# A change to a kernel

A Trainium2 kernel in raw Bass. Each change is traced through the code before it is run; then its result is given, and at the end why.

## The inputs

The reference program's inputs, by name, type and shape:

~~~text
L0_attn_x: float32 [4, 1024, 128]
L0_attn_W_in: float32 [256, 128]
L0_attn_W_state: float32 [128, 128]
L0_attn_W_dt: float32 [128, 128]
L0_attn_b_dt: float32 [128]
L0_attn_A_log: float32 [128]
L0_attn_W_C: float32 [128, 128]
L0_attn_D: float32 [128]
L0_attn_W_out: float32 [128, 128]
L0_ffn_gate_w: float32 [128, 8]
L0_ffn_gate_b: float32 [8]
L0_ffn_w1: float32 [8, 128, 512]
L0_ffn_b1: float32 [8, 512]
L0_ffn_w2: float32 [8, 512, 128]
L0_ffn_b2: float32 [8, 128]
L0_ffn_ln_g: float32 [128]
L0_ffn_ln_b: float32 [128]
L1_attn_xw: float32 [128]
L1_attn_rW: float32 [128, 128]
L1_attn_kW: float32 [128, 128]
L1_attn_vW: float32 [128, 128]
L1_attn_gW: float32 [128, 128]
L1_attn_r_la: float32 [64, 128]
L1_attn_r_lb: float32 [128, 64]
L1_attn_r_ll: float32 [128]
L1_attn_k_la: float32 [64, 128]
L1_attn_k_lb: float32 [128, 64]
L1_attn_k_ll: float32 [128]
L1_attn_v_la: float32 [64, 128]
L1_attn_v_lb: float32 [128, 64]
L1_attn_v_ll: float32 [128]
L1_attn_g_la: float32 [64, 128]
L1_attn_g_lb: float32 [128, 64]
L1_attn_g_ll: float32 [128]
L1_attn_d_la: float32 [64, 128]
L1_attn_d_lb: float32 [128, 64]
L1_attn_d_ll: float32 [128]
L1_attn_ln_w: float32 [8]
L1_attn_ln_b: float32 [8]
L1_attn_oW: float32 [128, 128]
L1_attn_init_state: float32 [16, 8, 8]
L1_attn_u: float32 [128]
L1_ffn_wg: float32 [8, 128]
L1_ffn_w1: float32 [8, 256, 128]
L1_ffn_w3: float32 [8, 256, 128]
L1_ffn_w2: float32 [8, 128, 256]
~~~

## The kernel

This version passes the check below. Parts that the changes do not touch are left out, as marked.

~~~python
from contextlib import ExitStack
import concourse.bass as bass
from concourse import mybir
F32 = mybir.dt.float32
F32R = mybir.dt.float32r
I32 = mybir.dt.int32
AX = mybir.AxisListType
ALU = mybir.AluOpType
ACT = mybir.ActivationFunctionType
P = 128
D = 128
NB, SEQ = 4, 1024
TOK = NB * SEQ
TILE = 512
SUB = TILE // P
NT = TOK // TILE
PAIRS = NT // 2
E = 8
FF = 512
FI = 256
WIDE = FF + FF // P
assert 2 * FI == FF
HEADS, HD = 16, 8
LORA = 64
# ... lines 25 to 30 left out
GROUPS = TOK // P
# ... lines 32 to 45 left out
VECTORS = ["L0_attn_b_dt", "L0_attn_A_log", "L0_attn_D", "L1_attn_xw", "L1_attn_r_ll", "L1_attn_k_ll",
           "L1_attn_v_ll", "L1_attn_g_ll", "L1_attn_d_ll", "L1_attn_u"]
COL = {n: i for i, n in enumerate(VECTORS)}
COL_WG = len(VECTORS)
COL_LNW = COL_WG + E
COL_LNB = COL_LNW + 1
COLS = COL_LNB + 1
# ... lines 53 to 58 stand in the diff
        self.eng, self.sem, self.before, self.held, self.n = eng, sem, before, held, 0
    def step(self, ins):
        ins.then_inc(self.sem, 1)
        self.n += 1
    def settle(self):
        self.eng.wait_ge(self.sem, self.before + self.n)
# ... lines 65 to 67 left out
class Layer:
# ... lines 69 to 71 left out
    def sb(self, name, shape, dt=F32):
        return self.ctx.enter_context(self.nc.sbuf_tensor(f"{self.name}_{name}", shape, dt))
    def bank(self, name):
        return self.ctx.enter_context(self.nc.psum_tensor(f"{self.name}_{name}", [P, TILE], F32))
# ... lines 76 to 87 left out
def clear(eng, res, slots_x, p, later):
# ... lines 89 to 91 left out
    eng.dma_start(slots_x[start * P:(start + n) * P, :].rearrange("(t p) d -> p t d", p=P),
                  res["zeros"][:, :, :].broadcast_to([P, n, D])).then_inc(later[f"slots_zeroed{p}"], 16)
def setup(nc, ins, x, res, ident, slots_x, later):
    with ExitStack() as ctx:
        L = Layer(nc, ctx, "setup")
# ... lines 97 to 102 left out
        def _(sp):
            tokens = ins["L0_attn_x"].rearrange("b (g p) d -> p (b g) d", p=P)
# ... lines 105 to 107 left out
            small(ident[:, :], ins["const_ident"])
            small(res["gate0"][:, :], ins["L0_ffn_gate_w"])
            small(res["gate_bias"][:, :], row(ins["L0_ffn_gate_b"]).broadcast_to([P, E]))
            small(res["before"][:, :], ins["const_before"])
            small(res["tile_start"][:, :], ins["const_tile_start"])
            small(res["post_g"][:, :], row(ins["L0_ffn_ln_g"]).broadcast_to([P, D]))
            small(res["post_b"][:, :], row(ins["L0_ffn_ln_b"]).broadcast_to([P, D]))
            sp.wait_ge(first_in, 16)
        @block.gpsimd
        def _(pool):
# ... lines 118 to 122 left out
            pool.memset(res["eps"][:, :], EPS)
# ... lines 124 to 127 left out
def first_loads(sp, ins, x, res, slots_x, later):
    tokens = ins["L0_attn_x"].rearrange("b (g p) d -> p (b g) d", p=P)
    first = PARTS_OF[("gelu",)][0][0]
    sp.dma_start(x[:, first:, :], tokens[:, first:, :]).then_inc(later["x_in"], 16)
    clear(sp, res, slots_x, 0, later)
    sp.dma_start(res["w1"][:, :, 0:FF], ins["L0_ffn_w1"].rearrange("e d f -> d e f")).then_inc(later["gelu_in"], 16)
    sp.dma_start(res["w1"][:, :, FF:WIDE], ins["b1_columns"]).then_inc(later["gelu_in"], 16)
    clear(sp, res, slots_x, 1, later)
# ... lines 136 to 142 stand in the diff
    loads = []
    def load(dst, src, sem="attention_in"):
        loads.append(lambda eng: eng.dma_start(dst, src).then_inc(later[sem], 16))
    load(block_diag[:, :], ins["const_block"])
    load(raw_sq[:, 0:2, :], ins["L0_attn_W_in"].rearrange("(a p) d -> p a d", p=P))
    for k, n in enumerate(("L0_attn_W_state", "L0_attn_W_dt", "L0_attn_W_C", "L0_attn_W_out", "L1_attn_rW",
                           "L1_attn_kW", "L1_attn_vW", "L1_attn_gW", "L1_attn_oW")):
        load(raw_sq[:, 2 + k, :], ins[n])
    for q in LORAS:
# ... lines 152 to 157 stand in the diff
             ins[n].rearrange("(a b j) -> a b j", a=1, b=1).broadcast_to([1, HEADS, HD]))
    for n in VECTORS:
        load(raw_cols[COL[n]:COL[n] + 1, :], row(ins[n]))
    load(raw_cols[COL_WG:COL_WG + E, :], ins["L1_ffn_wg"])
    assert len(loads) == ATTENTION_LOADS
    for first in range(0, E, E // QUARTERS):
        es, rows = slice(first, first + E // QUARTERS), slice(first * FI // P, (first + E // QUARTERS) * FI // P)
        for n, w in (("raw_s1", "L1_ffn_w1"), ("raw_s3", "L1_ffn_w3")):
            load(res[n][:, rows, :], ins[w][es].rearrange("e (c p) h -> p (e c) h", p=P), "swiglu_in")
        load(res["raw_s2"][:, es, :], ins["L1_ffn_w2"][es].rearrange("e h i -> h e i"), "swiglu_in")
    return loads
def attention_weights(nc, L, res, ident, block_diag, attention_in):
    raw_sq, raw_la, raw_lb = (res[n] for n in ("raw_sq", "raw_la", "raw_lb"))
    row_of_j = L.sb("row_of_j", [P, HD])
    t1, t2, t3 = (L.sb(n, [P, 1]) for n in ("t1", "t2", "t3"))
    weight_turned = L.sem("weight_turned")
    weight_copied = L.sem("weight_copied")
    acted, summed = L.sem("acted"), L.sem("summed")
# ... lines 176 to 183 stand in the diff
    def transposes(pe, banks):
        assert len(jobs) <= 4 * len(banks)
        pe.wait_ge(attention_in, 16 * ATTENTION_LOADS)
        for k, (src, _dst, rows, _cols) in enumerate(jobs):
            pe.transpose(place(banks, k), src, ident[0:rows, 0:rows]).then_inc(weight_turned, 1)
    def copies(act, banks):
        for k, (_src, dst, _rows, _cols) in enumerate(jobs):
            act.wait_ge(weight_turned, min((k // 4 + 1) * 4, len(jobs)))
            act.copy(dst, place(banks, k)).then_inc(weight_copied, 1)
    def rates(act):
# ... lines 194 to 198 left out
        act.activation(t3[:, :], t2[:, :], ACT.Ln, bias=1.0).then_inc(acted, 1)
        act.wait_ge(summed, 2)
        act.activation(res["floor"][:, :], res["neg_rate"][:, :], ACT.Exp, scale=DT_MAX).then_inc(acted, 1)
    def spreads(dve):
        dve.wait_ge(attention_in, 16 * ATTENTION_LOADS)
        dve.tensor_reduce(row_of_j[:, :], ident[:, :].rearrange("p (h j) -> p j h", j=HD), AX.X, ALU.add).then_inc(split, 1)
        dve.wait_ge(split, 1)
        for j in range(HD):
            dve.tensor_scalar(res["spread"][:, j, :], block_diag[:, :], row_of_j[:, j:j + 1], None, ALU.mult)
    def negated(dve):
        dve.wait_ge(acted, 3)
        dve.scalar_tensor_tensor(t1[:, :], a_log, 0.0, t3[:, :], ALU.max, ALU.add).then_inc(summed, 1)
        dve.wait_ge(summed, 1)
        dve.tensor_scalar(res["neg_rate"][:, :], t1[:, :], RATE_EPS, -1.0, ALU.add, ALU.mult).then_inc(summed, 1)
    def head_matrices(pool):
        pool.wait_ge(attention_in, 16 * ATTENTION_LOADS)
        pool.memset(res["sel"][:, :, :], 0.0).then_inc(misc, 1)
        pool.wait_ge(misc, 1)
        for j in range(HD):
            pool.tensor_copy(res["sel"][:, j, :].rearrange("p (h j) -> p h j", j=HD)[:, :, j],
                             block_diag[:, :].rearrange("p (h j) -> p h j", j=HD)[:, :, j]).then_inc(misc, 1)
# ... lines 220 to 225 stand in the diff
    PARTITIONS = PARTS_OF[kinds]
    NPARTS = PARTS * len(kinds)
    ALL = range(NPARTS)
    STAGE = [p // PARTS for p in ALL]
    KIND = [kinds[STAGE[p]] for p in ALL]
# ... lines 231 to 246 left out
    both, behind = len(kinds) > 1, PARTS
# ... lines 248 to 257 left out
    gate_of = {"gelu": res["gate0"][:, :], "swiglu": res["cols"][:, COL_WG:COL_WG + E]}
    base_of = {"gelu": res["e_temp"], "swiglu": res["e_one"]}
    with ExitStack() as ctx:
        L = Layer(nc, ctx, name)
        xn = L.sb("xn", [P, GROUPS, D])
        apart = res["raw_s2"][:, :, :].rearrange("p e f -> p (e f)").rearrange("p (g d) -> p g d", d=D)
        of = lambda t, first, p: t[:, first:first + PART_GROUPS[p], :]
        tokens = [of(xn, GROUP0[p], p) for p in range(PARTS)]
# ... lines 266 to 281 left out
        def by_part(n, shape, drawers, dt=F32, parts=ALL):
# ... lines 283 to 335 left out
        chain, held = L.sem("dve_chain"), L.sem("held")
# ... lines 337 to 350 left out
        out_ready, y_done = L.sem("out_ready"), L.sem("y_done")
# ... lines 352 to 357 left out
        shifted = L.sem("shifted")
# ... lines 359 to 387 left out
        def _(sp):
            table_of = {"gelu": res.get("w1"), "swiglu": res["s13"]}
            used_of = {"gelu": hid_ready, "swiglu": h_ready}
            def load(i, stage):
                at = i - ITER0[stage]
                sp.dma_start(xs[:, bass.ds((i & 1) * BODY, BODY), :],
                             slots_x[bass.ds(at * (BODY * P), BODY * P), :].rearrange("(j p) d -> p j d", p=P)).then_inc(loaded, 16)
# ... lines 395 to 452 left out
        def _(pe):
# ... lines 454 to 491 left out
            def second_products(s, j, e, kind):
                pe.wait_ge(hid_ready, s + (1 + BANKS))
                if j % SET == 0:
                    pe.wait_ge(y_done, s + SET)
# ... lines 496 to 500 left out
                last.then_inc(out_ready, 1)
# ... lines 502 to 524 left out
            pe.sem_inc(out_ready, RING)
# ... lines 526 to 567 left out
        def _(act):
            def copy_set(k, half):
                act.wait_ge(turned, k + 1)
                act.wait_ge(h_ready, k * SET + SET)
                act.copy(xsT[half][:, :, :], turn[:, 0:SET * P].rearrange("p (j d) -> p j d", j=SET)).then_inc(set_ready, 1)
            def nonlinear(s, j, kind):
                act.wait_ge(h_ready, s + 1 + 2 * SET)
                if kind == "gelu":
                    act.wait_ge(out_ready, s + 1)
                    for c in range(CH[kind]):
                        last = act.activation(hid[:, j % RING, c * P:(c + 1) * P], hb[j][:, c * P:(c + 1) * P], ACT.Gelu,
                                              bias=weights[:, j, FF + c:FF + c + 1])
# ... lines 580 to 582 left out
            def store(k, odd, stage):
                act.wait_ge(y_done, k * SET + 3 * SET)
# ... lines 585 to 593 left out
            def copy_tokens(p, q):
# ... lines 595 to 597 left out
                act.copy(xT[:, n % XT, :], early[p][q][:, :]).then_inc(xt_copied, 1)
# ... lines 599 to 666 left out
        def _(dve):
            ch = Steps(dve, chain, 0, held)
            def stats(p):
# ... lines 670 to 681 left out
                dve.tensor_scalar(group(ve, p), mv[:, COL0[p]:COL0[p] + PART_GROUPS[p], 1], EPS, None, ALU.add).then_inc(var_ready, 1)
# ... lines 683 to 689 left out
            def route(p):
# ... lines 691 to 702 left out
                dve.tensor_tensor(diff[p][:, :], top[p][:, :, 1], top[p][:, :, 0], ALU.subtract).then_inc(diff_ready, 1)
# ... lines 704 to 711 left out
            def gates(p):
# ... lines 713 to 731 left out
                dve.tensor_reduce(own[p][:, :, :], picked[p][:, :, :, :], AX.X, ALU.add).then_inc(gates_ready, 1)
            def places(p):
# ... lines 734 to 766 left out
                dve.tensor_scalar(index[p][:, :, :], place[p][:, :, :], -1.0, None, ALU.add).then_inc(index_ready, 1)
            def table(p):
# ... lines 769 to 781 left out
                for d in reversed(range(DIGITS - 1)):
                    to = packed[:, d % 2, lo:hi] if d else words[:, lo:hi]
                    ins = dve.scalar_tensor_tensor(to, so_far, float(E), digit(d), ALU.mult, ALU.add)
# ... lines 785 to 787 left out
                    else:
                        ins.then_inc(table_ready, 1)
                    so_far = to
            def multiply(s, j):
                dve.wait_ge(sil_ready, s + (1 - TILE0[kinds.index("swiglu") * PARTS]))
                dve.wait_ge(out_ready, s + 1)
                dve.tensor_tensor(hid[:, j % RING, 0:FI], sil[:, j, :], hb[j][:, FI:2 * FI], ALU.mult).then_inc(hid_ready, 1)
            def output(k, half, kk, es, kind):
                dve.wait_ge(out_ready, k * SET + SET + RING)
                dve.wait_ge(stored[half], kk * 16 + 16)
                if kind == "gelu":
                    for n in range(SET):
                        y, o = ys[half][:, n, :], ob[half][:, n * D:(n + 1) * D]
                        dve.tensor_tensor(y, o, res["bias"][:, bass.ds(es[n] * D, D)], ALU.add).then_inc(y_done, 1)
                else:
                    dve.tensor_copy(ys[half][:, :, :], ob[half][:, 0:SET * D].rearrange("p (j d) -> p j d", j=SET)).then_inc(y_done, SET)
# ... lines 804 to 824 left out
            def combine(p, q):
# ... lines 826 to 834 left out
                if KIND[p] == "swiglu":
                    xt = x[:, GROUP0[p] + q * SUB:GROUP0[p] + (q + 1) * SUB, :]
                    dve.scalar_tensor_tensor(xt, y[0][:, wide, :], 0.5, xt, ALU.mult, ALU.add).then_inc(combined, 1)
            def norm(p, q):
# ... lines 839 to 851 left out
                dve.tensor_scalar(ve2[p][:, wide], mv2[p][:, wide, 1], EPS, None, ALU.add).then_inc(var2, 1)
# ... lines 853 to 855 left out
            def finish(p, q):
# ... lines 857 to 862 left out
                dve.wait_ge(shifted, QUAD0[p] + q + 1)
# ... lines 864 to 867 left out
            dve.sem_inc(y_done, 2 * SET)
# ... lines 869 to 981 left out
        def _(pool):
# ... lines 983 to 989 left out
            def shift():
                xt = x[:, shifts.n * SUB:(shifts.n + 1) * SUB, :]
# ... lines 992 to 1119 left out
def state_space(nc, x, res, ident, swiglu_in):
    STEPS_OF_TIME = SEQ // TILE
# ... lines 1122 to 1124 left out
    with ExitStack() as ctx:
        L = Layer(nc, ctx, "ssm")
        per_batch = lambda n, shape=(P, TILE): [L.sb(f"{n}{b}", list(shape)) for b in range(NB)]
        xn = per_batch("xn", (P, SUB, D))
# ... lines 1129 to 1134 left out
        bank_a = [L.bank(f"bank_a{b}") for b in range(NB)]
        bank_b = [L.bank(f"bank_b{b}") for b in range(NB)]
# ... lines 1137 to 1139 left out
        (var_ready, rstd_ready, xn_ready, xt_ps, xt_ready, ug_ready, u_ready, tanh_done, sg_done, dt_ready, bt_ready,
         abs_done, exp_done, ln_done, max_done, dt_done, decay_done, scan_done, y_ready, gated, z_ready, out_ready,
         added, chain) = (L.sem(n) for n in names)
# ... lines 1143 to 1145 left out
        for half, raw in enumerate(("raw_s1", "raw_s3")):
# ... lines 1147 to 1155 left out
        def _(pe):
# ... lines 1157 to 1164 left out
            with pe.Fori(0, STEPS_OF_TIME) as k:
# ... lines 1166 to 1171 left out
                for b in range(NB):
                    pe.wait_ge(xt_ready, c + b + 1)
                    pe.matmul(bank_a[b][:, :], w("Wu"), xT[b][:, :], start=True, stop=True)
                    pe.wait_ge(added, c + b + 1)
                    pe.matmul(bank_b[b][:, :], w("Wgate"), xT[b][:, :], start=True, stop=True).then_inc(ug_ready, 1)
                for b in range(NB):
                    pe.wait_ge(u_ready, c + b + 1)
                    pe.matmul(bank_a[b][:, :], w("Wdt"), u[b][:, :], start=True, stop=True).then_inc(dt_ready, 1)
                for b in range(NB):
                    pe.wait_ge(sg_done, c + b + 1)
                    pe.matmul(bank_b[b][:, :], w("Wstate"), u[b][:, :], start=True, stop=True).then_inc(bt_ready, 1)
                for b in range(NB):
                    pe.wait_ge(scan_done, c + b + 1)
                    pe.matmul(bank_a[b][:, :], w("WC"), h[b][:, :], start=True, stop=True).then_inc(y_ready, 1)
                for b in range(NB):
# ... lines 1187 to 1189 left out
                    last.then_inc(out_ready, 1)
        @block.scalar
        def _(act):
            for n, (_srcs, dst) in enumerate(weights):
                act.wait_ge(weights_turned, n + 1)
                act.copy(dst, banks[n % len(banks)][:, :].rearrange("p (c d) -> p c d", d=dst.shape[-1])).then_inc(weights_copied, 1)
            for k in range(STEPS_OF_TIME):
                c = k * NB
                for b in range(NB):
                    act.wait_ge(xt_ps, c + b + 1)
                    act.copy(xT[b][:, :], bank_a[b][:, :]).then_inc(xt_ready, 1)
                for b in range(NB):
                    act.wait_ge(ug_ready, c + b + 1)
                    act.copy(u[b][:, :], bank_a[b][:, :]).then_inc(u_ready, 1)
                    act.activation(sg[b][:, :], bank_b[b][:, :], ACT.Tanh, scale=0.5).then_inc(tanh_done, 1)
                for b in range(NB):
                    act.wait_ge(dt_ready, c + b + 1)
                    act.activation(ab[b][:, :], bank_a[b][:, :], ACT.Abs, bias=col("L0_attn_b_dt")).then_inc(abs_done, 1)
# ... lines 1208 to 1210 left out
                for b in range(NB):
                    act.wait_ge(exp_done, c + b + 1)
                    act.activation(ab[b][:, :], ab[b][:, :], ACT.Ln, bias=1.0).then_inc(ln_done, 1)
# ... lines 1214 to 1216 left out
                if k + 1 < STEPS_OF_TIME:
                    for b in range(NB):
                        act.wait_ge(shift_ready, c + b + 1)
                        act.wait_ge(xt_ps, c + b + 1)
                        for s in range(SUB):
                            last = act.activation(xn[b][:, s, :], of_group(x, k + 1 + b * STEPS_OF_TIME, s), ACT.Identity,
                                                  bias=shift[b][:, s:s + 1], scale=rstd[k + 1][b][:, s:s + 1])
                        last.then_inc(xn_ready, 1)
        @block.vector
        def _(dve):
            for b in range(NB):
                last = dve.memset(carry[b][:, :], 0.0)
            last.then_inc(chain, 1)
            dve.sem_inc(added, NB)
            ch = Steps(dve, chain, 1)
            def stats(k, batches):
# ... lines 1233 to 1242 left out
                for b in batches:
                    dve.tensor_scalar(ve[k][b][:, :], mv[k][b][:, :, 1], EPS, None, ALU.add).then_inc(var_ready, 1)
# ... lines 1245 to 1253 left out
            for k in range(STEPS_OF_TIME):
                c = k * NB
                for b in range(NB):
                    dve.wait_ge(tanh_done, c + b + 1)
                    dve.scalar_tensor_tensor(sg[b][:, :], sg[b][:, :], 1.0, bank_b[b][:, :], ALU.add, ALU.mult).then_inc(sg_done, 1)
                    if k + 1 < STEPS_OF_TIME:
                        stats(k + 1, [b])
                for b in range(NB):
                    dve.wait_ge(dt_ready, c + b + 1)
                    dve.wait_ge(abs_done, c + b + 1)
                    dve.tensor_scalar(dt[b][:, :], bank_a[b][:, :], col("L0_attn_b_dt"), 0.0, ALU.add, ALU.max).then_inc(max_done, 1)
                for b in range(NB):
                    dve.wait_ge(ln_done, c + b + 1)
                    dve.wait_ge(max_done, c + b + 1)
                    dve.tensor_tensor(dt[b][:, :], dt[b][:, :], ab[b][:, :], ALU.add).then_inc(dt_done, 1)
# ... lines 1269 to 1273 left out
                for pair in PAIRS:
# ... lines 1275 to 1278 left out
                    for b in pair:
                        dve.wait_ge(bt_ready, c + b + 1)
                        ch.step(dve.scalar_tensor_tensor(nbt[b][:, :], dt[b][:, :], 1.0, bank_b[b][:, :], ALU.subtract, ALU.mult))
                    ch.settle()
                    for b in pair:
                        dve.tensor_tensor_scan(h[b][:, :], dt[b][:, :], nbt[b][:, :], carry[b][:, 0:1], ALU.mult, ALU.subtract)\
                            .then_inc(scan_done, 1)
                for b in range(NB):
                    dve.wait_ge(scan_done, c + b + 1)
                    ch.step(dve.tensor_copy(carry[b][:, :], h[b][:, TILE - 1:TILE]))
                for b in range(NB + 1):
                    if b < NB:
                        dve.wait_ge(y_ready, c + b + 1)
                        dve.scalar_tensor_tensor(sg[b][:, :], bank_a[b][:, :], 0.5, sg[b][:, :], ALU.mult, ALU.mult).then_inc(gated, 1)
                    if b > 0:
                        dve.wait_ge(gated, c + b)
                        dve.scalar_tensor_tensor(sg[b - 1][:, :], xT[b - 1][:, :], col("L0_attn_D"), sg[b - 1][:, :], ALU.mult, ALU.add)\
                            .then_inc(z_ready, 1)
                for b in range(NB):
                    dve.wait_ge(out_ready, c + b + 1)
                    xt = of_tile(x, k + b * STEPS_OF_TIME)
                    dve.tensor_tensor(xt, xt, bank_b[b][:, :].rearrange("p (s d) -> p s d", s=SUB), ALU.add).then_inc(added, 1)
# ... lines 1301 to 1306 left out
def receptance(nc, x, res, ident, block_diag):
    STEPS_OF_TIME = SEQ // TILE
    col = lambda n: res["cols"][:, COL[n]:COL[n] + 1]
    w = lambda n: res["sqT"][:, SQ[n], :]
    with ExitStack() as ctx:
        L = Layer(nc, ctx, "rwkv")
        per_batch = lambda n, shape=(P, TILE): [L.sb(f"{n}{b}", list(shape)) for b in range(NB)]
        xn = per_batch("xn", (P, SUB, D))
# ... lines 1315 to 1325 stand in the diff
        bank_a = [L.bank(f"bank_a{b}") for b in range(NB)]
        bank_b = [L.bank(f"bank_b{b}") for b in range(NB)]
        S = {}
# ... lines 1329 to 1336 stand in the diff
        mid = lambda b: xT[b][:, 1:TILE + 1]
# ... lines 1338 to 1367 stand in the diff
                        pe.wait_ge(S["xin_ready"], k * (NP * NB) + n * NB + b + 1)
                        if n == 0:
                            pe.wait_ge(S["tanh_vg"], c + b + 1)
                        else:
                            pe.wait_ge(S["copied"], k * (3 * NB) + (n - 1) * NB + b + 1)
                        pe.matmul(bank_b[b][:, :], w(p + "W"), q[p][b][:, :], start=True, stop=True).then_inc(S["proj_ready"], 1)
                for n, p in enumerate(LORAS):
                    expand(n, p)
                    if n >= 1:
# ... lines 1377 to 1387 stand in the diff
                def values(j):
                    for b in range(NB):
                        if j == 0:
                            pe.wait_ge(S["bonus_done"], c + b + 1)
                            pe.wait_ge(S["vl_ready"], c + b + 1)
                        else:
                            pe.wait_ge(S["scan_done"], k * (HD * NB) + (j - 1) * NB + b + 1)
                        pe.matmul(bank_a[b][:, :], res["spread"][:, j, :], vh[b][:, :], start=True, stop=False)
                        pe.matmul(bank_a[b][:, :], res["spread"][:, j, :], vl[b][:, :], start=False, stop=True).then_inc(S["ve_ready"], 1)
# ... lines 1397 to 1421 stand in the diff
            act.wait_ge(S["acts"], 1)
            with act.Fori(0, STEPS_OF_TIME) as k:
                c = k * NB
                for b in range(NB):
# ... lines 1426 to 1432 stand in the diff
                    act.wait_ge(S["la_vg"], c + b + 1)
# ... lines 1434 to 1440 stand in the diff
                        act.copy({"r": q["r"], "k": q["k"], "v": v}[p][b][:, :], bank_b[b][:, :]).then_inc(S["copied"], 1)
                for b in range(NB):
                    act.wait_ge(S["copied"], k * (3 * NB) + 2 * NB + b + 1)
                    act.copy(vh[b][:, :], v[b][:, :]).then_inc(S["vh_ready"], 1)
                for b in range(NB):
                    act.wait_ge(S["proj_ready"], k * (4 * NB) + 3 * NB + b + 1)
# ... lines 1447 to 1453 stand in the diff
                for b in range(NB):
                    act.wait_ge(S["exp1"], c + b + 1)
                    act.activation(q["d"][b][:, :], q["d"][b][:, :], ACT.Exp, scale=-1.0).then_inc(S["w_ready"], 1)
                for j in range(HD):
                    n = k * (HD * NB) + j * NB
                    for b in range(NB):
                        if j == 0 and b == 0:
                            act.wait_ge(S["carried"], k * (HD * NB) + 1)
                        if j >= 2:
                            act.wait_ge(S["m_done"], k * (HD * NB) + (j - 2) * NB + b + 1)
                        act.copy(tw[b][:, j % 2, 0:1], carry[b][:, j:j + 1]).then_inc(S["first_ready"], 1)
                    for b in range(NB):
                        act.wait_ge(S["first_ready"], n + b + 1)
# ... lines 1467 to 1477 stand in the diff
        @block.vector
        def _(dve):
            for b in range(NB):
                last = dve.tensor_copy(carry[b][:, :], res["state0"][:, :])
# ... lines 1482 to 1487 stand in the diff
                        last = dve.bn_stats(st[k][b][:, s, :], of_group(x, k + b * STEPS_OF_TIME, s))
                ch.step(last)
                ch.settle()
                for b in batches:
                    for s in range(SUB):
# ... lines 1493 to 1495 left out
                for b in batches:
                    dve.tensor_scalar(ve[k][b][:, :], mv[k][b][:, :, 1], EPS, None, ALU.add).then_inc(S["var_ready"], 1)
            def normalise(k, b):
# ... lines 1499 to 1501 left out
                for s in range(SUB):
                    last = dve.tensor_scalar(xn[b][:, s, :], of_group(x, k + b * STEPS_OF_TIME, s), mv[k][b][:, s, 0:1],
                                             rstd[k][b][:, s:s + 1], ALU.subtract, ALU.mult)
# ... lines 1505 to 1508 left out
            for k in range(STEPS_OF_TIME):
                c = k * NB
                for n in range(NB + 1):
                    if n < NB:
                        dve.wait_ge(S["xt_ready"], c + n + 1)
                        dve.tensor_tensor(dx[n][:, :], xT[n][:, 0:TILE], mid(n), ALU.subtract).then_inc(S["dx_ready"], 1)
# ... lines 1515 to 1518 left out
                    dve.scalar_tensor_tensor(lx[b][:, :], dx[b][:, :], col("L1_attn_xw"), mid(b), ALU.mult, ALU.add).then_inc(S["lx_ready"], 1)
                def mix(n, p):
                    for b in range(NB):
                        dve.wait_ge(S["lb_ready"], k * (NP * NB) + n * NB + b + 1)
                        dve.scalar_tensor_tensor(q[p][b][:, :], bank_a[b][:, :], col(f"L1_attn_{p}_ll"), dx[b][:, :], ALU.add, ALU.mult)\
# ... lines 1524 to 1532 stand in the diff
                    dve.wait_ge(S["vh_ready"], c + b + 1)
                    dve.tensor_tensor(vl[b][:, :], v[b][:, :], vh[b][:, :].bitcast(F32), ALU.subtract).then_inc(S["vl_ready"], 1)
                for b in range(NB):
                    dve.wait_ge(S["tanh_g"], c + b + 1)
                    dve.scalar_tensor_tensor(q["g"][b][:, :], q["g"][b][:, :], 1.0, bank_b[b][:, :], ALU.add, ALU.mult).then_inc(S["sg_done"], 1)
                for b in range(NB):
                    dve.wait_ge(S["bonus_ps"], c + b + 1)
                    dve.tensor_tensor(v[b][:, :], v[b][:, :], bank_a[b][:, :], ALU.mult).then_inc(S["bonus_done"], 1)
                for j in range(HD):
                    n = k * (HD * NB) + j * NB
                    for b in range(NB):
                        dve.wait_ge(S["ve_ready"], n + b + 1)
                        dve.tensor_tensor(bank_a[b][:, :], q["k"][b][:, :], bank_a[b][:, :], ALU.mult).then_inc(S["kv_done"], 1)
                    for b in range(NB):
                        if j == 0:
                            dve.wait_ge(S["w_ready"], c + b + 1)
                            dve.wait_ge(S["carried"], k * (HD * NB) + 1)
                        if j >= 2:
                            dve.wait_ge(S["m_done"], k * (HD * NB) + (j - 2) * NB + b + 1)
                            dve.wait_ge(S["carried"], k * (HD * NB) + (j - 2) * NB + b + 2)
# ... lines 1553 to 1582 stand in the diff
                for b in range(NB):
                    pool.wait_ge(S["var_ready"], k * NB + b + 1)
                    pool.tensor_tensor(rstd[k][b][:, :], ve[k][b][:, :], res["neg_half"][:, 0:SUB], ALU.pow).then_inc(S["rstd_ready"], 1)
                for n, p in enumerate(LORAS):
                    for b in range(NB):
                        pool.wait_ge(S["scaled"], k * (NP * NB) + n * NB + b + 1)
                        pool.tensor_tensor(q[p][b][:, :], q[p][b][:, :], mid(b), ALU.add).then_inc(S["xin_ready"], 1)
                for j in range(HD):
                    n = k * (HD * NB) + j * NB
                    for b in range(NB):
                        pool.wait_ge(S["first_ready"], n + b + 1)
                        pool.wait_ge(S["scan_done"], n + b + 1)
                        if j >= 1:
                            pool.wait_ge(S["sum_done"], k * (HD * NB) + (j - 1) * NB + b + 1)
                        pool.tensor_tensor(T(b, 2), tw[b][:, j % 2, 0:TILE], q["r"][b][:, :], ALU.mult).then_inc(S["m_done"], 1)
def build(nc, ins, out, layers=6):
    with ExitStack() as ctx:
        def sb(name, shape, dt=F32):
            return ctx.enter_context(nc.sbuf_tensor(name, shape, dt))
        x = sb("x", [P, NT * SUB, D])
# ... lines 1603 to 1609 stand in the diff
                         ("gate0", [P, E]), ("before", [P, P]), ("ones", [P, P]), ("tile_start", [1, MOST_TILES]), ("zeros", [P, 1, D]),
                         ("post_g", [P, D]), ("post_b", [P, D])):
            res[n] = sb(n, shape)
        res["spread"] = sb("spread", [P, HD, P], F32R)
        res["cols"] = res["laT"][:, 2, LORA:LORA + COLS]
        later = {n: nc.alloc_semaphore(name=n) for n in ("x_in", *(f"slots_zeroed{p}" for p in range(PARTS)), "gelu_in", "bias_in", "attention_in", "swiglu_in")}
        slots_x = nc.dram_tensor("slots_x", (PLACES, D), F32).ap()
        slots_y = nc.dram_tensor("slots_y", (PLACES, D), F32).ap()
        with ExitStack() as raw:
            for n, shape in (("raw_s1", [P, E * FI // P, D]), ("raw_s3", [P, E * FI // P, D]), ("raw_s2", [P, E, FI]),
                             ("s13", [P, E, FF]), ("s2", [P, E * FI // P, D])):
                res[n] = raw.enter_context(nc.sbuf_tensor(n, shape, F32))
            as_groups = lambda t: t.rearrange("p e f -> p (e f)").rearrange("p (g d) -> p g d", d=D)
            idle_first = [as_groups(res["s13"][:, k * E // 2:(k + 1) * E // 2, :]) for k in range(TOP)]
            idle = [res[n][:, :, :] for n in ("raw_s1", "raw_s3")]
            with ExitStack() as first:
# ... lines 1626 to 1632 stand in the diff
                    mixture(nc, "gelu0", ("gelu",), x, res, ident, slots_x, slots_y, idle_first, later,
                            attention_loads(ins, res, block_diag, later), block_diag,
                            start=lambda sp: first_loads(sp, ins, x, res, slots_x, later))
                if layers > 1:
                    state_space(nc, x, res, ident, later["swiglu_in"])
                raw_only.close()
                if layers > 2:
                    mixture(nc, "gelu1", ("gelu", "swiglu"), x, res, ident, slots_x, slots_y, idle)
            if layers > 4:
                receptance(nc, x, res, ident, block_diag)
            if layers > 5:
                mixture(nc, "swiglu1", ("swiglu",), x, res, ident, slots_x, slots_y, idle, out=out)
# ... lines 1645 to 1651 left out
def kernel(**inputs):
# ... lines 1653 to 1660 left out
    given["const_block"] = _np.kron(_np.eye(HEADS, dtype=_np.float32), _np.ones((HD, HD), _np.float32))
# ... lines 1662 to 1664 left out
    for n, a in given.items():
        arrays[f"in_{n}"] = a
        aps[n] = nc.dram_tensor(f"in_{n}", a.shape, _mybir.dt.from_np(a.dtype), kind="ExternalInput").ap()
# ... lines 1668 to 1671 left out
~~~

## The check

Each version is built for the chip and then run in the instruction-level simulator with its race detector on. The run must end, and the outputs must be finite and agree with the reference within bounds. A version can fail by a data race, a semaphore race, a deadlock, NaN or inf, wrong values, a read of memory that it has not written, or a refusal by the build. The simulator fills memory that was never written with NaN and refuses most reads of bytes that still belong to an earlier tile.

## Change 1, to the kernel above

~~~diff
--- before.py
+++ after.py
@@ -53,6 +53,7 @@
 SQUARES = ["Wu", "Wgate", "Wstate", "Wdt", "WC", "Wout", "rW", "kW", "vW", "gW", "oW"]
 LORAS = "rkvgd"
 SQ = {n: i for i, n in enumerate(SQUARES)}
+SWAPPED = [3, 4, 2]
 LA = {"r": (0, 0), "k": (0, 1), "v": (1, 0), "g": (1, 1), "d": (2, 0)}
 class Steps:
     def __init__(self, eng, sem, before, held=None):
@@ -136,7 +137,7 @@
     sp.dma_start(res["w2"][:, :, :], ins["L0_ffn_w2"].rearrange("e (c p) d -> p (e c) d", p=P)).then_inc(later["gelu_in"], 16)
     sp.dma_start(res["bias"][:, :], ins["L0_ffn_b2"].rearrange("(a e) f -> a (e f)", a=1).broadcast_to([P, E * D])).then_inc(later["bias_in"], 16)
 QUARTERS = 4
-ATTENTION_LOADS = 1 + 1 + 9 + 2 * len(LORAS) + 1 + 2 + len(VECTORS) + 1
+ATTENTION_LOADS = 1 + 1 + 9 + 3 * len(LORAS) + 1 + 2 + len(VECTORS) + 1
 def attention_loads(ins, res, block_diag, later):
     raw_sq, raw_la, raw_lb = (res[n] for n in ("raw_sq", "raw_la", "raw_lb"))
     raw_cols = raw_la[LORA:LORA + COLS, 2, :]
@@ -152,6 +153,7 @@
         pair, half = LA[q]
         load(raw_la[half * LORA:(half + 1) * LORA, pair, :], ins[f"L1_attn_{q}_la"])
         load(raw_lb[:, pair, half * LORA:(half + 1) * LORA], ins[f"L1_attn_{q}_lb"])
+        load(raw_lb[:, SWAPPED[pair], (1 - half) * LORA:(2 - half) * LORA], ins[f"L1_attn_{q}_lb"])
     load(res["state0"][:, :], ins["L1_attn_init_state"].rearrange("h i j -> (h i) j"))
     for c, n in ((COL_LNW, "L1_attn_ln_w"), (COL_LNB, "L1_attn_ln_b")):
         load(raw_cols[c:c + 1, :].rearrange("a (h j) -> a h j", j=HD),
@@ -176,8 +178,7 @@
     split, misc = L.sem("split"), L.sem("misc")
     jobs = [(raw_la[0:LORA + COLS, 2, :], res["laT"][:, 2, 0:LORA + COLS], LORA + COLS, P)]
     jobs += [(raw_la[:, k, :], res["laT"][:, k, :], P, P) for k in range(2)]
-    jobs += [(raw_lb[:, k, :], res["lbT"][:, k, :], P, P) for k in range(2)]
-    jobs += [(raw_lb[:, 2, 0:LORA], res["lbT"][0:LORA, 2, :], P, LORA)]
+    jobs += [(raw_lb[:, k, :], res["lbT"][:, k, :], P, P) for k in range(5)]
     jobs += [(raw_sq[:, k, :], res["sqT"][:, k, :], P, P) for k in range(len(SQUARES))]
     a_log = res["cols"][:, COL["L0_attn_A_log"]:COL["L0_attn_A_log"] + 1]
     place = lambda banks, k: banks[k // 4][0:jobs[k][3], (k % 4) * P:(k % 4) * P + jobs[k][2]]
@@ -220,6 +221,8 @@
         pool.tensor_scalar_mul(res["head_mean"][:, :], block_diag[:, :], 1.0 / HD).then_inc(misc, 1)
         pool.wait_ge(misc, 2 + HD)
         pool.tensor_tensor(res["head_centre"][:, :], ident[:, :], res["head_mean"][:, :], ALU.subtract).then_inc(misc, 1)
+        pool.tensor_tensor(res["sel"][:, :, :], res["sel"][:, :, :],
+                           res["head_mean"][:, :].rearrange("p (a d) -> p a d", a=1).broadcast_to([P, HD, P]), ALU.subtract).then_inc(misc, 1)
     return {"transposes": transposes, "copies": copies, "rates": rates, "spreads": spreads, "negated": negated, "head_matrices": head_matrices}
 def mixture(nc, name, kinds, x, res, ident, slots_x, slots_y, spare, begun=None, prefetch=(), block_diag=None, out=None, start=None):
     STAGES = range(len(kinds))
@@ -1315,11 +1318,19 @@
         xT = per_batch("xT", (P, TILE + 1))
         spare = lambda n: [res[n][:, :, :].rearrange("p a b -> p (a b)")[:, b * TILE:(b + 1) * TILE] for b in range(NB)]
         dx, lx = spare("raw_s1"), spare("raw_s3")
+        swapped = L.sb("swapped", [P, 2, P])
+        own_half = lambda b: slice(b % 2 * LORA, (b % 2 + 1) * LORA)
+        la_of = lambda b, k: swapped[:, k, :] if b % 2 else res["laT"][:, k, :]
+        def lb_of(b, p):
+            pair, half = LA[p]
+            rows = slice((half + b) % 2 * LORA, ((half + b) % 2 + 1) * LORA)
+            return rows, res["lbT"][rows, SWAPPED[pair] if b % 2 else pair, :]
         tw = per_batch("tw", (P, 3, TILE + 1))
         q = {p: per_batch("q" + p) for p in LORAS}
         v = spare("raw_s2")
         vh, vl = ([L.sb(f"{n}{b}", [P, TILE], F32R) for b in range(NB)] for n in ("vh", "vl"))
         carry = per_batch("carry", (P, HD))
+        half_ln = L.sb("half_ln", [P, 2])
         y = [t[:, :] for t in per_batch("y")]
         per_step = lambda n, *shape: [per_batch(f"{n}{k}_", (P, *shape)) for k in range(STEPS_OF_TIME)]
         st, mv, ve, rstd = per_step("st", SUB, 6), per_step("mv", SUB, 2), per_step("ve", SUB), per_step("rstd", SUB)
@@ -1329,8 +1340,8 @@
         for n in ("var_ready", "rstd_ready", "xn_ready", "xt_ps", "xt_ready", "dx_ready", "lx_ready", "la_rk", "la_vg", "la_d",
                   "tanh_rk", "tanh_vg", "tanh_d", "lb_ready", "scaled", "xin_ready", "proj_ready", "copied", "tanh_g", "sg_done",
                   "la_d2", "tanh_d2", "lb_d2", "exp1", "w_ready", "ruk_done", "bonus_ps", "bonus_done",
-                  "vh_ready", "vl_ready", "ve_ready", "kv_done", "first_ready", "scan_done", "carried", "m_done", "sum_done", "y_done", "centred", "squared", "var_ps",
-                  "ln_done", "rs_done", "normed", "shifted", "o_ready", "out_ready", "added", "chain", "acts"):
+                  "vh_ready", "vl_ready", "ve_ready", "kv_done", "first_ready", "scan_done", "carried", "m_done", "sum_done", "squared", "var_ps",
+                  "ln_done", "rs_done", "la_swapped", "normed", "o_ready", "out_ready", "added", "chain", "acts"):
             S[n] = L.sem(n)
         block = ctx.enter_context(nc.Block())
         NP = len(LORAS)
@@ -1338,30 +1349,31 @@
         T = lambda b, k: tw[b][:, k, 0:TILE]
         @block.tensor
         def _(pe):
+            pe.wait_ge(S["la_swapped"], 4)
             with pe.Fori(0, STEPS_OF_TIME) as k:
                 c = k * NB
                 for b in range(NB):
                     pe.wait_ge(S["xn_ready"], c + b + 1)
                     for s in range(SUB):
-                        last = pe.transpose(bank_a[b][:, s * P:(s + 1) * P], xn[b][:, s, :], ident[:, :])
+                        last = pe.transpose(bank_b[b][:, s * P:(s + 1) * P], xn[b][:, s, :], ident[:, :])
                     last.then_inc(S["xt_ps"], 1)
                 for b in range(NB):
                     pe.wait_ge(S["lx_ready"], c + b + 1)
-                    pe.matmul(bank_a[b][:, :], res["laT"][:, 0, :], lx[b][:, :], start=True, stop=True).then_inc(S["la_rk"], 1)
                     pe.wait_ge(S["added"], c + b + 1)
-                    pe.matmul(bank_b[b][:, :], res["laT"][:, 1, :], lx[b][:, :], start=True, stop=True).then_inc(S["la_vg"], 1)
+                    pe.matmul(bank_a[b][:, :], la_of(b, 0), lx[b][:, :], start=True, stop=True).then_inc(S["la_rk"], 1)
+                    pe.matmul(bank_b[b][:, :], la_of(b, 1), lx[b][:, :], start=True, stop=True).then_inc(S["la_vg"], 1)
                 for b in range(NB):
                     pe.wait_ge(S["tanh_rk"], c + b + 1)
-                    pe.matmul(bank_a[b][0:LORA, :], res["laT"][:, 2, 0:LORA], lx[b][:, :], start=True, stop=True).then_inc(S["la_d"], 1)
+                    pe.matmul(bank_a[b][own_half(b), :], res["laT"][:, 2, 0:LORA], lx[b][:, :], start=True, stop=True).then_inc(S["la_d"], 1)
                 def expand(n, p):
-                    pair, half = LA[p]
-                    rows = slice(half * LORA, (half + 1) * LORA)
+                    pair = LA[p][0]
                     for b in range(NB):
+                        rows, lb = lb_of(b, p)
                         if n == 0:
                             pe.wait_ge(S["tanh_d"], c + b + 1)
                         else:
                             pe.wait_ge(S["scaled"], k * (NP * NB) + (n - 1) * NB + b + 1)
-                        pe.matmul(bank_a[b][:, :], res["lbT"][rows, pair, :], tw[b][rows, pair, 0:TILE], start=True, stop=True)\
+                        pe.matmul(bank_a[b][:, :], lb, tw[b][rows, pair, 0:TILE], start=True, stop=True)\
                             .then_inc(S["lb_ready"], 1)
                 def project(n, p):
                     for b in range(NB):
@@ -1377,11 +1389,12 @@
                         project(n - 1, LORAS[n - 1])
                 for b in range(NB):
                     pe.wait_ge(S["xin_ready"], k * (NP * NB) + 4 * NB + b + 1)
-                    pe.matmul(bank_a[b][0:LORA, :], res["laT"][:, 2, 0:LORA], q["d"][b][:, :], start=True, stop=True).then_inc(S["la_d2"], 1)
+                    pe.matmul(bank_a[b][own_half(b), :], res["laT"][:, 2, 0:LORA], q["d"][b][:, :], start=True, stop=True).then_inc(S["la_d2"], 1)
                 for b in range(NB):
                     pe.wait_ge(S["tanh_d2"], c + b + 1)
                     pe.wait_ge(S["sg_done"], c + b + 1)
-                    pe.matmul(bank_b[b][:, :], res["lbT"][0:LORA, 2, :], tw[b][0:LORA, 2, 0:TILE], start=True, stop=True).then_inc(S["lb_d2"], 1)
+                    rows, lb = lb_of(b, "d")
+                    pe.matmul(bank_b[b][:, :], lb, tw[b][rows, 2, 0:TILE], start=True, stop=True).then_inc(S["lb_d2"], 1)
                 for b in range(NB):
                     pe.wait_ge(S["ruk_done"], c + b + 1)
                     pe.matmul(bank_a[b][:, :], block_diag[:, :], lx[b][:, :], start=True, stop=True).then_inc(S["bonus_ps"], 1)
@@ -1397,25 +1410,33 @@
                 def head_sums(j):
                     for b in range(NB):
                         pe.wait_ge(S["m_done"], k * (HD * NB) + j * NB + b + 1)
-                        pe.matmul(bank_b[b][:, :], res["sel"][:, j, :], T(b, 2), start=j == 0, stop=j == HD - 1).then_inc(S["sum_done"], 1)
+                        pe.matmul(bank_b[b][:, :], res["sel"][:, j, :], T(b, 2), start=False, stop=j == HD - 1).then_inc(S["sum_done"], 1)
+                def bonuses():
+                    for b in range(NB):
+                        pe.wait_ge(S["bonus_done"], c + b + 1)
+                        pe.wait_ge(S["exp1"], c + b + 1)
+                        pe.matmul(bank_b[b][:, :], res["head_centre"][:, :], v[b][:, :], start=True, stop=False)
                 for j in range(HD):
                     values(j)
-                    if j >= 1:
+                    if j == 0:
+                        bonuses()
+                    else:
                         head_sums(j - 1)
                 head_sums(HD - 1)
                 for b in range(NB):
-                    pe.wait_ge(S["y_done"], c + b + 1)
-                    pe.matmul(bank_a[b][:, :], res["head_centre"][:, :], y[b], start=True, stop=True).then_inc(S["centred"], 1)
-                for b in range(NB):
                     pe.wait_ge(S["squared"], c + b + 1)
-                    pe.matmul(bank_b[b][:, :], res["head_mean"][:, :], lx[b][:, :], start=True, stop=True).then_inc(S["var_ps"], 1)
+                    pe.matmul(bank_a[b][:, :], res["head_mean"][:, :], lx[b][:, :], start=True, stop=True).then_inc(S["var_ps"], 1)
                 for b in range(NB):
                     pe.wait_ge(S["o_ready"], c + b + 1)
                     for s in range(SUB):
-                        last = pe.matmul(bank_b[b][:, s * P:(s + 1) * P], y[b][:, s * P:(s + 1) * P], w("oW"), start=True, stop=True)
+                        last = pe.matmul(bank_a[b][:, s * P:(s + 1) * P], y[b][:, s * P:(s + 1) * P], w("oW"), start=True, stop=True)
                     last.then_inc(S["out_ready"], 1)
         @block.scalar
         def _(act):
+            for pair in range(2):
+                for half in range(2):
+                    act.copy(swapped[:, pair, half * LORA:(half + 1) * LORA], res["laT"][:, pair, (1 - half) * LORA:(2 - half) * LORA])\
+                        .then_inc(S["la_swapped"], 1)
             for b in range(NB):
                 last = act.activation(xT[b][:, TILE:TILE + 1], ident[:, 0:1], ACT.Copy, scale=0.0)
             last.then_inc(S["acts"], 1)
@@ -1426,7 +1447,7 @@
                     act.wait_ge(S["xt_ps"], c + b + 1)
                     act.copy(xT[b][:, 0:1], xT[b][:, TILE:TILE + 1]).then_inc(S["acts"], 1)
                     act.wait_ge(S["acts"], c + b + 2)
-                    act.copy(mid(b), bank_a[b][:, :]).then_inc(S["xt_ready"], 1)
+                    act.copy(mid(b), bank_b[b][:, :]).then_inc(S["xt_ready"], 1)
                 for b in range(NB):
                     act.wait_ge(S["la_rk"], c + b + 1)
                     act.activation(T(b, 0), bank_a[b][:, :], ACT.Tanh).then_inc(S["tanh_rk"], 1)
@@ -1434,7 +1455,7 @@
                     act.activation(T(b, 1), bank_b[b][:, :], ACT.Tanh).then_inc(S["tanh_vg"], 1)
                 for b in range(NB):
                     act.wait_ge(S["la_d"], c + b + 1)
-                    act.activation(tw[b][0:LORA, 2, 0:TILE], bank_a[b][0:LORA, :], ACT.Tanh).then_inc(S["tanh_d"], 1)
+                    act.activation(tw[b][own_half(b), 2, 0:TILE], bank_a[b][own_half(b), :], ACT.Tanh).then_inc(S["tanh_d"], 1)
                 for n, p in enumerate("rkv"):
                     for b in range(NB):
                         act.wait_ge(S["proj_ready"], k * (4 * NB) + n * NB + b + 1)
@@ -1447,7 +1468,7 @@
                     act.activation(q["g"][b][:, :], bank_b[b][:, :], ACT.Tanh, scale=0.5).then_inc(S["tanh_g"], 1)
                 for b in range(NB):
                     act.wait_ge(S["la_d2"], c + b + 1)
-                    act.activation(tw[b][0:LORA, 2, 0:TILE], bank_a[b][0:LORA, :], ACT.Tanh).then_inc(S["tanh_d2"], 1)
+                    act.activation(tw[b][own_half(b), 2, 0:TILE], bank_a[b][own_half(b), :], ACT.Tanh).then_inc(S["tanh_d2"], 1)
                 for b in range(NB):
                     act.wait_ge(S["lb_d2"], c + b + 1)
                     act.activation(q["d"][b][:, :], bank_b[b][:, :], ACT.Exp, bias=col("L1_attn_d_ll")).then_inc(S["exp1"], 1)
@@ -1467,11 +1488,11 @@
                         act.wait_ge(S["scan_done"], n + b + 1)
                         act.copy(carry[b][:, j:j + 1], tw[b][:, j % 2, TILE:TILE + 1]).then_inc(S["carried"], 1)
                 for b in range(NB):
-                    act.wait_ge(S["centred"], c + b + 1)
-                    act.activation(lx[b][:, :], bank_a[b][:, :], ACT.Square).then_inc(S["squared"], 1)
+                    act.wait_ge(S["sum_done"], k * (HD * NB) + (HD - 1) * NB + b + 1)
+                    act.activation(lx[b][:, :], bank_b[b][:, :], ACT.Square).then_inc(S["squared"], 1)
                 for b in range(NB):
                     act.wait_ge(S["var_ps"], c + b + 1)
-                    act.activation(lx[b][:, :], bank_b[b][:, :], ACT.Ln, bias=res["eps"][:, 0:1]).then_inc(S["ln_done"], 1)
+                    act.activation(lx[b][:, :], bank_a[b][:, :], ACT.Ln, bias=res["eps"][:, 0:1]).then_inc(S["ln_done"], 1)
                 for b in range(NB):
                     act.wait_ge(S["ln_done"], c + b + 1)
                     act.activation(lx[b][:, :], lx[b][:, :], ACT.Exp, scale=-0.5).then_inc(S["rs_done"], 1)
@@ -1482,6 +1503,7 @@
             last.then_inc(S["carried"], 1)
             dve.sem_inc(S["added"], NB)
             ch = Steps(dve, S["chain"], 0)
+            ch.step(dve.tensor_scalar(half_ln[:, :], res["cols"][:, COL_LNW:COL_LNB + 1], 0.5, None, ALU.mult))
             def stats(k, batches):
                 for b in batches:
                     for s in range(SUB):
@@ -1524,9 +1546,10 @@
                             .then_inc(S["scaled"], 1)
                 for n, p in enumerate(LORAS):
                     mix(n, p)
-                    if n == 4:
+                    if n == 3:
                         for b in range(NB):
-                            dve.wait_ge(S["copied"], k * (3 * NB) + 2 * NB + b + 1)
+                            dve.wait_ge(S["copied"], k * (3 * NB) + NB + b + 1)
+                            dve.wait_ge(S["la_d"], c + b + 1)
                             dve.scalar_tensor_tensor(lx[b][:, :], q["r"][b][:, :], col("L1_attn_u"), q["k"][b][:, :], ALU.mult, ALU.mult)\
                                 .then_inc(S["ruk_done"], 1)
                 for b in range(NB):
@@ -1553,30 +1576,22 @@
                         dve.wait_ge(S["kv_done"], n + b + 1)
                         dve.tensor_tensor_scan(tw[b][:, j % 2, 1:TILE + 1], q["d"][b][:, :], bank_a[b][:, :], carry[b][:, j:j + 1],
                                                ALU.mult, ALU.add).then_inc(S["scan_done"], 1)
-                for b in range(NB):
-                    dve.wait_ge(S["sum_done"], k * (HD * NB) + (HD - 1) * NB + b + 1)
-                    dve.tensor_tensor(y[b], bank_b[b][:, :], v[b][:, :], ALU.add).then_inc(S["y_done"], 1)
                 if k + 1 < STEPS_OF_TIME:
                     stats(k + 1, range(NB))
                     for b in range(NB):
                         normalise(k + 1, b)
-                for n in range(NB + 2):
+                for n in range(NB + 1):
                     if n < NB:
                         dve.wait_ge(S["rs_done"], c + n + 1)
-                        dve.tensor_tensor(y[n], bank_a[n][:, :], lx[n][:, :], ALU.mult).then_inc(S["normed"], 1)
-                    if 0 <= n - 1 < NB:
+                        dve.scalar_tensor_tensor(y[n], bank_b[n][:, :], half_ln[:, 0:1], lx[n][:, :], ALU.mult, ALU.mult).then_inc(S["normed"], 1)
+                    if n >= 1:
                         b = n - 1
                         dve.wait_ge(S["normed"], c + b + 1)
-                        dve.tensor_scalar(y[b], y[b], res["cols"][:, COL_LNW:COL_LNW + 1], res["cols"][:, COL_LNB:COL_LNB + 1],
-                                          ALU.mult, ALU.add).then_inc(S["shifted"], 1)
-                    if n >= 2:
-                        b = n - 2
-                        dve.wait_ge(S["shifted"], c + b + 1)
-                        dve.scalar_tensor_tensor(y[b], q["g"][b][:, :], 0.5, y[b], ALU.mult, ALU.mult).then_inc(S["o_ready"], 1)
+                        dve.scalar_tensor_tensor(y[b], y[b], half_ln[:, 1:2], q["g"][b][:, :], ALU.add, ALU.mult).then_inc(S["o_ready"], 1)
                 for b in range(NB):
                     dve.wait_ge(S["out_ready"], c + b + 1)
                     xt = of_tile(x, k + b * STEPS_OF_TIME)
-                    dve.tensor_tensor(xt, xt, bank_b[b][:, :].rearrange("p (s d) -> p s d", s=SUB), ALU.add).then_inc(S["added"], 1)
+                    dve.tensor_tensor(xt, xt, bank_a[b][:, :].rearrange("p (s d) -> p s d", s=SUB), ALU.add).then_inc(S["added"], 1)
         @block.gpsimd
         def _(pool):
             for k in range(STEPS_OF_TIME):
@@ -1603,7 +1618,7 @@
         ident = sb("ident", [P, P])
         block_diag = sb("block_diag", [P, P])
         res = {}
-        for n, shape in (("sqT", [P, len(SQUARES), P]), ("laT", [P, 3, P]), ("lbT", [P, 3, P]),
+        for n, shape in (("sqT", [P, len(SQUARES), P]), ("laT", [P, 3, P]), ("lbT", [P, 5, P]),
                          ("sel", [P, HD, P]), ("head_mean", [P, P]), ("head_centre", [P, P]),
                          ("state0", [P, HD]), ("neg_rate", [P, 1]), ("floor", [P, 1]), ("eps", [P, 1]), ("neg_half", [P, MOST]),
                          ("e_temp", [P, MOST]), ("e_one", [P, MOST]), ("replace", [P, GROUPS, 8]), ("gate_bias", [P, E]),
@@ -1626,7 +1641,7 @@
                 for n, shape in (("w1", [P, E, WIDE]), ("w2", [P, E * FF // P, D]), ("bias", [P, E * D])):
                     res[n] = first.enter_context(nc.sbuf_tensor(n, shape, F32))
                 raw_only = first.enter_context(ExitStack())
-                for n, shape in (("raw_sq", [P, len(SQUARES), P]), ("raw_la", [P, 3, P]), ("raw_lb", [P, 3, P])):
+                for n, shape in (("raw_sq", [P, len(SQUARES), P]), ("raw_la", [P, 3, P]), ("raw_lb", [P, 5, P])):
                     res[n] = raw_only.enter_context(nc.sbuf_tensor(n, shape, F32))
                 setup(nc, ins, x, res, ident, slots_x, later)
                 if layers > 0:
~~~

### Trace

1. Hunks in diff order.
 - `SWAPPED = [3, 4, 2]`; `ATTENTION_LOADS` takes `3 * len(LORAS)`; each LoRA gets one more load into `raw_lb`.
 - `jobs`: five full `lbT` transposes replace two full and one half.
 - Pool: an in-place subtract on `sel`.
 - `receptance`: new `swapped`, `half_ln`, `lb_of`, `own_half`; semaphores `y_done`, `centred`, `shifted` go, `la_swapped` comes.
 - PE: transposes go to `bank_b`, la/lb operands depend on b parity, `bonuses()` is new, `head_sums` uses `start=False`, the centring matmul is gone, variance and output go to `bank_a`.
 - ACT: four swap copies; several reads change bank.
 - DVE: `half_ln`, ruk moved to n == 3, the `y_done` add removed, the tail shortened. `lbT` and `raw_lb` grow to 5 slots.

2. Loads. Before: 1+1+9+10+1+2+10+1 = 35; now 40, matching five extra calls in the loop. Slots: r (pair 0, half 0) also goes to slot 3 columns 64:128; k to slot 3 columns 0:64; v and g fill slot 4 likewise; d fills slot 2 columns 64:128. Its own load fills 0:64. All five slots are fully written, so the full transpose of slot 2 reads no unwritten bytes. The consumers wait for `16 * ATTENTION_LOADS`, now 640. How `prefetch` is paced is in left-out lines.

3. Jobs: 1+2+5+11 = 19 against 17. Both need five banks under `4 * len(banks)`. The last job, 18, waits for min(20, 19) = 19, which the transposes reach. Nothing is short.

4. `sel`. Pool waits misc 2+HD = 10: memset 1, eight copies, `head_mean`. The subtract therefore sees finished `sel` and `head_mean`, in the same partitions. Its neighbour writes only `head_centre`. Is the algebra right? Head mean applied to `sel_j.T @ m_j` gives 1/8 of the head's sum of m_j in every row of the head, exactly `head_mean.T @ m_j`. So `sel_j - head_mean` yields centred sums, and `head_centre` on `v` centres the bonus. The accumulated `bank_b` equals the old centred y.

5. Parity of LoRA halves. For b=1, `swapped[:, 0, 0:64]` holds laT columns 64:128, so k emerges in rows 0:64 and r in 64:128. `lb_of(1,"r")` gives rows 64:128 of `lbT` slot 3, which is r's lb. k: rows 0:64 of slot 3, k's lb. d: rows 64:128 of slot 2. b=0 and b=2 give the old operands, b=3 repeats b=1. Stationary and moving operands start at the same partition. The d output `bank_a[b][64:128, :]` starts at 64, a start the Trainium skill's TensorE page allows as a column tile. ACT reads and writes the same half. PE waits `la_swapped` 4, after all four copies.

6. Start of a step. Does the transpose into `bank_b[b]` at k=1 overtake DVE's `normed` read? `xn_ready` is signalled earlier on DVE, so it does not protect. PE has already waited `o_ready` for all b; that increment follows DVE's wait on `normed`. ACT's Square is covered by `squared`. Then `la_rk` writes `bank_a` only after `added` c+b+1 (1..4 at k=0 from `sem_inc`, 5..8 at k=1), after the residual read. `la_vg` overwrites `bank_b` after `lx_ready`, which follows `xt_ready`, the ACT copy. Both hold.

7. ruk at n == 3. It overwrites `lx[b]`, read by la_rk, la_vg and la_d matmuls. `dve.wait_ge(S["la_d"], c + b + 1)` covers all three, since matmuls complete in order. `copied` at k*12+4+b+1 means `q["k"][b]` is copied, r earlier. Can it deadlock? PE order is e0, e1, p0, e2, p1, e3, p2, e4, p3. `mix(3)` needs e3, issued after p1, so the k projection is already done and ACT can copy. e4 waits `scaled` of n=3, signalled before ruk. No cycle. The dropped wait for the v copy is replaced by `vh_ready`, as ACT waits for v's `copied` before making `vh`. The bonus matmul into `bank_a` has waited `tanh_d2`, and mix(4)'s read is covered by `xin_ready` of n=4.

8. `bonuses()`. At j=0 PE runs values(0), then the `head_centre` matmul with start=True, after `bonus_done` and `exp1`. The latter is ACT's last read of `bank_b`; the DVE read is behind `sg_done`, waited before lb_d2. It has no increment; later `sum_done` on the same PE covers it. Then j=1 does head_sums(0) with start=False, and so on to head_sums(7). Does any start=True hit `bank_b[b]` in between? values(j) writes `bank_a` only, and each b has its own bank. The group opens correctly and accumulates nine terms. The next ACT write of `v[b]` waits a later `proj_ready`.

9. Tail. ACT waits `sum_done` k*32+28+b+1, which is 29..32 at k=0 and 61..64 at k=1, and squares `bank_b` into `lx`; the last PE reader of `lx`, the bonus product, is earlier on PE. The variance matmul writes `bank_a` after `squared`; the last scan read of `bank_a` is behind `scan_done`, `m_done`, and PE's own wait. Ln reads after `var_ps`. `normed` reads `bank_b` after `rs_done`. The output matmul on `bank_a` waits `o_ready`, behind `rs_done` and hence Ln. Four starts in one bank use disjoint columns, no accumulation is pending, so clearing the bits harms nothing.

10. Removed waits. DVE no longer waits `sum_done`; did that guard `tw` slots 0 and 1 against next-step scans? Now `rs_done` follows `squared`, then `sum_done`, then `m_done`, so pool's reads are ordered. `y` is rewritten at k=1 only after `out_ready` of k=0. No waiter for the three deleted names is printed.

11. `half_ln`. COL_LNW and COL_LNB are adjacent, giving two columns. It takes chain value 1; `stats` adds a step and settles on it before any use. Result: (0.5·w·c·rs + 0.5·b)·g equals the old 0.5·g·(w·c·rs + b). The first op has one PSUM input, legal on VectorE; `half_ln` is a [P,1] scalar.

12. Space in `receptance`. Growth is 1 KiB `lbT`, 1 KiB `swapped`, 8 bytes. Residents are about 89,000 bytes; locals xn 8192, xT 8208, tw 24624, q 40960, vh/vl 16384, y 8192, others small. About 198,000 against about 212,800 bytes. The gelu0 stage grows by 2 KiB; its total cannot be formed because locals are left out.

13. Weighing. No fault survives. The riskiest new access is the transpose into `bank_b` at k=1 while DVE may still read it; it is closed by `pe.wait_ge(S["o_ready"], c + b + 1)`. Residual risk sits in the left-out prefetch pacing and the gelu0 stage's space. The forecast is that it will pass.

Verdict before the run: it passes the check (chance of passing: 86 in 100).

### Result

The version passed the check.

## Why change 1 passed

A near version failed with a data race:

~~~text
PsumBankConflict: PSUM bank conflict (core 0): PE WRITE(rwkv_bank_b0) and the earlier Activation READ(rwkv_bank_b0) both use PSUM bank 4, partitions 0-31, and nothing orders them: the earlier instruction is Activation instruction #1436 and engine PE is only synchronized with Activation instructions through #1435.
Prior Instruction I-21775 : ACT Activation wait:S[rwkv_lb_d2]>=R[Activation_tmp_21632] out=[dt.float32@rwkv_qd0_set:[[512, 128], [1, 512]]] in=[dt.float32@rwkv_bank_b0_set:[[512, 128], [1, 512]], dt.float32@laT_set+328:[[384, 128], [1, 1]], 1, 0] func=ActivationFunctionType.Exp  update:S[rwkv_exp1]++1
[cut]
~~~

From that version to this one:

~~~diff
--- before.py
+++ after.py
@@ -1415,4 +1415,5 @@
                     for b in range(NB):
                         pe.wait_ge(S["bonus_done"], c + b + 1)
+                        pe.wait_ge(S["exp1"], c + b + 1)
                         pe.matmul(bank_b[b][:, :], res["head_centre"][:, :], v[b][:, :], start=True, stop=False)
                 for j in range(HD):
~~~

The new `bonuses()` in `receptance` is the place that could most easily break. At `j == 0` its `head_centre` matmul opens a group in `bank_b[b]` with `start=True`. The ACT instruction that last used that bank is the `ACT.Exp` reading the `lb_d2` result.

In the kernel before the change, the first head sum opened `bank_b[b]` only after `m_done`. The chain was `exp1`, then `w_ready`, then DVE's first scan and its `scan_done`, then Pool's `m_done`, so the Exp had already finished. The bonus matmul comes before that chain. `bonus_done` and the `vl_ready` waited in `values(0)` say nothing about the Exp.

The near version lacked `pe.wait_ge(S["exp1"], c + b + 1)`. Its message names this pair: PE WRITE of `rwkv_bank_b0` against the Activation READ of #1436, the Exp that updates `rwkv_exp1`, with PE synchronized only through #1435. The added wait orders them, at 1 to 4 for `k` = 0 and 5 to 8 for `k` = 1.

The deciding rule, from the PSUM skill page and the message alike: two engines using one bank and quadrant must be ordered. The page says an actual overlap raises `PSUM_COLLISION` on the chip; neither version was run there.

The trace in hindsight. The forecast was right. Step 8 decided it: it tied the `start=True` bonus matmul to `exp1` as ACT's last read of `bank_b`, and the near run shows that pair unordered without that wait. Step 13 ranked the transpose into `bank_b` at k=1 as riskier, though that is closed by `o_ready`. Left-out lines carried part of step 2 (prefetch pacing), step 6 (`lx_ready` after `xt_ready`), step 11 (the first `stats` call) and step 12 (the gelu0 space). The pass settles the doubts about pacing and space for this build and simulator run.

To carry over. When a matmul that opens a PSUM group moves ahead of the wait chain that used to precede it, look for the last reader of that bank on each other engine and require a wait that covers that very read.
